# A change to a kernel

A Trainium2 kernel in Tile for eight cores. Each change is traced through the code before it is run; then its result is given, and at the end why.

## The inputs

From the reference program:

~~~python
kernel_name = 'mk_vit_tower_d1_tok_img768_r4_e8acd8'
~~~

The reference program's inputs, by name, type and shape, before any split over the cores:

~~~text
x: bfloat16 [64, 3, 224, 224]
L0_tok_freq_weight_h: bfloat16 [16]
L0_tok_freq_weight_w: bfloat16 [9]
L0_tok_proj_w: bfloat16 [192, 432]
L0_tok_proj_b: bfloat16 [192]
L0_tok_cls_token: bfloat16 [1, 1, 192]
L0_tok_position_embeddings: bfloat16 [1, 197, 192]
L0_attn_A_re: bfloat16 [192, 64]
L0_attn_A_im: bfloat16 [192, 64]
L0_attn_B_mat: bfloat16 [192, 64]
L0_attn_C_mat: bfloat16 [192, 64]
L0_attn_delta: bfloat16 [192]
L0_ffn_router_w: bfloat16 [192, 8]
L0_ffn_w_gate: bfloat16 [8, 192, 192]
L0_ffn_w_up: bfloat16 [8, 192, 192]
L0_ffn_w_down: bfloat16 [8, 192, 192]
L0_ffn_ws_gate: bfloat16 [192, 768]
L0_ffn_ws_up: bfloat16 [192, 768]
L0_ffn_ws_down: bfloat16 [768, 192]
L0_ffn_sg_w: bfloat16 [192, 1]
L0_ffn_sg_b: bfloat16 [1]
~~~

## The kernel

This version passes the check below. Parts that the changes do not touch are left out, as marked.

~~~python
import math
import ml_dtypes
import numpy as np
from concourse import bass, mybir
from concourse.libnrt import PhysicalAddress, get_dma_mask_from_physical, logical_to_physical_core_id
BF = mybir.dt.bfloat16
F32 = mybir.dt.float32
I32 = mybir.dt.int32
U32 = mybir.dt.uint32
A = mybir.AluOpType
ACTF = mybir.ActivationFunctionType
CORES = ("core_a", "core_b", "hbm")
GROUPS = [list(range(8))]
NB = 8
NP = 99
D = 192
# ... lines 17 to 27 left out
def _consts():
# ... lines 29 to 37 left out
    fw = np.concatenate([co, -si], axis=2) * valid[:, :, None, None]
    fw_ = fw.reshape(NP, -1)
    w = np.full((2, NP), 2.0 / n)
    w[0, 0] = w[1, NP - 1] = 1.0 / n
    ic = np.concatenate([co * w, -si * w], axis=2) * valid[:, :, None, None]
    c["fwic"] = _bf(np.concatenate([fw_, ic.transpose(3, 2, 1, 0).reshape(NP, -1)], axis=1))
# ... lines 44 to 51 left out
    kh, kw = np.arange(16)[:, None, None, None], np.arange(9)[None, :, None, None]
    ph, pw = np.arange(16)[None, None, :, None], np.arange(16)[None, None, None, :]
    g = np.cos(2 * np.pi * ((kh * ph + kw * pw) % 16) / 16) / 16
# ... lines 55 to 68 left out
    phs = np.concatenate(
        [
            np.broadcast_to(-0.25 * im, (128, 32)),
            np.broadcast_to(0.25 * im, (128, 7)),
            np.broadcast_to(0.25 + 0.25 * im, (128, 7)),
# ... lines 74 to 78 left out
    c["lp"] = np.ascontiguousarray(
        np.concatenate(
            [np.broadcast_to(lv, (128, 48)), phs, np.broadcast_to(np.arange(8.0), (128, 8))], axis=1
# ... lines 82 to 84 left out
def kernel(tc, ins, outs):
    nc = tc.nc
    ins = {k: v[tuple(slice(None) for _ in v.shape)] for k, v in ins.items()}
    out = outs[0]
    V, S, T, Pq = nc.vector, nc.scalar, nc.tensor, nc.gpsimd
    con = {k: nc.inline_tensor(v, name=f"c_{k}") for k, v in _consts().items()}
    from contextlib import ExitStack
    with ExitStack() as es:
        cp = es.enter_context(tc.sbuf_pool(name="cp", bufs=1))
        wk = es.enter_context(tc.sbuf_pool(name="wk", bufs=2))
        pa = es.enter_context(tc.psum_pool(name="pa", bufs=2))
        psa = es.enter_context(tc.psum_pool(name="psa", bufs=4))
        psy = es.enter_context(tc.psum_pool(name="psy", bufs=1))
        early = ExitStack()
        ep = early.enter_context(tc.sbuf_pool(name="ep", bufs=1))
        x = ins["x"]
        nat = ep.tile([24, 4, 2, 64], BF, name="nat")
        xh = ep.tile([112, 3, 3584], BF, name="xh")
        cb = cp.tile([128, 344], BF, name="cb")
        dlt = ep.tile([128, 24], BF, name="dlt")
        lp = cp.tile([128, 104], F32, name="lp")
        def ld(eng, o, i):
            eng.dma_start(out=o, in_=i)
        def ldnat(eng, i):
            src = ins[("L0_attn_A_re", "L0_attn_A_im", "L0_attn_B_mat", "L0_attn_C_mat")[i]]
            ld(eng, nat[:, i], src.unsqueeze(1).broadcast_to([24, 2, 64]))
        ld(nc.sync, lp[:], con["lp"][:, :])
# ... lines 112 to 115 left out
        ld(nc.sync, cb[:], con["cb"][:, :])
        ld(nc.scalar, dlt[:], ins["L0_attn_delta"][:].partition_broadcast(128))
        for c in range(3):
            ld(nc.sync, xh[:, c, :], x[:, c].rearrange("b (n p) w -> b n (p w)", n=14))
        idn = cb[:, 0:128]
        sel = cb[0:16, 128:344].rearrange("p (a b) -> p a b", a=3)
        io8 = lp[0:NP, 96:104]
# ... lines 123 to 126 left out
        ld(nc.gpsimd, pwn[:], ins["L0_tok_proj_w"].rearrange("(k p) f -> p k f", k=2))
        ld(nc.gpsimd, fwh[:, 0:1], ins["L0_tok_freq_weight_h"].unsqueeze(1))
        ld(nc.gpsimd, fwh[0:9, 1:2], ins["L0_tok_freq_weight_w"].unsqueeze(1))
        ld(nc.gpsimd, gm[:], con["g"][:, :].rearrange("p (a b) -> p a b", a=2))
        posb = cp.tile([NP, 2, D], F32, name="posb")
        posn = ep.tile([NP, 2, D], BF, name="posn")
        clsn = ep.tile([1, D], BF, name="clsn")
        pbb = ep.tile([NP, D], BF, name="pbb")
        pe = ins["L0_tok_position_embeddings"]
        V.memset(posn[:], 0.0)
        ld(nc.gpsimd, posn[0:98], pe[0, 0:196, :].rearrange("(p c) e -> p c e", c=2))
        ld(nc.gpsimd, posn[98:99, 0, :], pe[0, 196:197, :])
        ld(nc.gpsimd, clsn[:], ins["L0_tok_cls_token"][0])
        ld(nc.gpsimd, pbb[:], ins["L0_tok_proj_b"][:].partition_broadcast(NP))
        kd = ep.tile([64, 7, 4, NP], BF, name="kd")
        ld(nc.scalar, kd[:], con["kd"][:, :].rearrange("p (a b c) -> p a b c", a=7, b=4))
        fwic = cp.tile([NP, 2, 792], BF, name="fwic")
        ld(nc.sync, fwic[:], con["fwic"][:, :].rearrange("p (a b) -> p a b", a=2))
        fw = fwic[:, 0].rearrange("p (a b c) -> p a b c", a=2, b=4)
        ic = fwic[:, 1].rearrange("p (a b c) -> p a b c", a=4, b=2)
        rw = cp.tile([96, 2, 9], BF, name="rw")
        sgb = cp.tile([NP, 1], BF, name="sgb")
        ld(nc.scalar, rw[:, :, 0:8], ins["L0_ffn_router_w"].rearrange("(k p) e -> p k e", k=2))
        ld(nc.scalar, rw[:, :, 8:9], ins["L0_ffn_sg_w"].rearrange("(k p) e -> p k e", k=2))
        ld(nc.scalar, sgb[:], ins["L0_ffn_sg_b"][:].partition_broadcast(NP))
        wsg = cp.tile([96, 2, 768], BF, name="wsg")
        wsu = cp.tile([96, 2, 768], BF, name="wsu")
        wsd = cp.tile([128, 6, D], BF, name="wsd")
        weg = cp.tile([96, 2, 8, D], BF, name="weg")
        weu = cp.tile([96, 2, 8, D], BF, name="weu")
        wed = cp.tile([128, 12, D], BF, name="wed")
        ld(nc.sync, wsg[:], ins["L0_ffn_ws_gate"].rearrange("(k p) h -> p k h", k=2))
        ld(nc.sync, wsu[:], ins["L0_ffn_ws_up"].rearrange("(k p) h -> p k h", k=2))
        ld(nc.sync, wsd[:], ins["L0_ffn_ws_down"].rearrange("(m p) d -> p m d", p=128))
        every = cp.tile([NP, 8, 4, 24], BF, name="every")
        mine = ep.tile([NP, 4, 24], BF, name="mine")
        def tt(o, a, b, op, eng=V):
            eng.tensor_tensor(out=o, in0=a, in1=b, op=op)
        xt = cp.tile([128, 6, NB, 198], BF, name="xt")
        V.memset(xt[:, :, :, 0:1], 0.0)
        V.memset(xt[:, :, :, 197:198], 0.0)
        def reorder(c, eng):
            xr_ = ep.tile([112, 14, 256], BF, name="xr_", bufs=3)
            eng.tensor_copy(
                xr_[:].rearrange("p nw (ph pw) -> p nw ph pw", ph=16),
                xh[:, c, :].rearrange("p (ph nw pw) -> p nw ph pw", ph=16, nw=14),
            )
            return xr_
        def patch(c, xr_, engs):
            for n in range(4):
                hh, wh = n // 2, n % 2
                tps = psa.tile([128, 7, 112], BF, name="ps")
                for nw in range(7):
                    T.transpose(tps[:, nw, :], xr_[:, 7 * wh + nw, 128 * hh : 128 * hh + 128], idn[0:112, 0:112])
                dst = xt[:, 2 * c + hh, :, 1:197].rearrange("p b (h w) -> p b h w", w=14)[:, :, :, 7 * wh : 7 * wh + 7]
                sv = tps[:].rearrange("p w (b h) -> p b h w", b=8)
                if engs[n] is S:
                    S.copy(dst, sv)
                else:
                    engs[n].tensor_copy(dst, sv)
        with tc.manual_schedule():
            tp = psa.tile([128, 4, 24], BF, name="ps")
            for i in range(4):
                T.transpose(tp[:, i, :], nat[:, i].rearrange("p a b -> p (a b)"), idn[0:24, 0:24])
            pr = ep.tile([128, 4, 24], F32, name="pr")
            V.tensor_copy(pr[:], tp[:])
            dl = ep.tile([128, 24], F32, name="dl")
            V.tensor_copy(dl[:], dlt[:])
            sm = ep.tile([128, 16, 24], F32, name="sm")
            are, aim, bm, cm = (pr[:, i, :] for i in range(4))
            dr, di = sm[:, 0], sm[:, 1]
            tt(dr, dl[:], are, A.mult)
            V.scalar_tensor_tensor(out=di, in0=dl[:], scalar=1.0 / (2 * math.pi), in1=aim, op0=A.mult, op1=A.mult)
            th = ep.tile([128, 24, 48], F32, name="th")
            t2 = ep.tile([128, 24, 48], F32, name="t2")
            sn = th
            ex = ep.tile([128, 24, 39], F32, name="ex")
            MAGIC = 12582912.0
            ND = 16
            def angles(eng, d0, d1):
                n = d1 - d0
                o, o2 = th[:, d0:d1], t2[:, d0:d1]
                tt(o, di[:, d0:d1].unsqueeze(2).broadcast_to([128, n, 48]), lp[:, 0:48].unsqueeze(1).broadcast_to([128, n, 48]), A.mult, eng)
                tt(o, o, lp[:, 48:96].unsqueeze(1).broadcast_to([128, n, 48]), A.add, eng)
                eng.tensor_scalar(out=o2, in0=o, scalar1=MAGIC, scalar2=MAGIC, op0=A.add, op1=A.subtract)
                tt(o, o, o2, A.subtract, eng)
            tt(ex[:], dr.unsqueeze(2).broadcast_to([128, 24, 39]), lp[:, 0:39].unsqueeze(1).broadcast_to([128, 24, 39]), A.mult)
            S.activation(out=ex[:], in_=ex[:], func=ACTF.Exp)
            warm = ep.tile([128, 1], F32, name="warm")
            S.activation(out=warm[:], in_=lp[:, 0:1], func=ACTF.Silu)
            angles(Pq, ND, 24)
            angles(V, 0, ND)
            S.activation(out=sn[:], in_=th[:], func=ACTF.Sin, scale=6.283185)
            fps = psa.tile([72, 4], F32, name="ps")
            T.matmul(fps[:, 0:1], lhsT=sel[:, 0, :], rhs=fwh[:, 0:1], start=True, stop=True)
            T.matmul(fps[:, 1:2], lhsT=sel[:, 1, :], rhs=fwh[:, 0:1], start=True, stop=True)
            T.matmul(fps[:, 2:3], lhsT=sel[:, 2, :], rhs=fwh[:, 1:2], start=True, stop=True)
            pc = ep.tile([72, 3, 2, D], BF, name="pc")
            pps = []
            for hh in range(2):
                pp = psa.tile([72, 3, D], BF, name="ps")
                for c in range(3):
                    for e in range(2):
                        T.transpose(
                            pp[:, c, 96 * e : 96 * e + 96],
                            pwn[:, e, c * 144 + hh * 72 : c * 144 + hh * 72 + 72],
                            idn[0:96, 0:96],
                        )
                pps.append(pp)
            for hh in range(2):
                S.copy(pc[:, :, hh, :], pps[hh][:])
            hot = psy.tile([128, 344], F32, name="y0")
            for _ in range(20):
                T.matmul(hot[:], lhsT=idn, rhs=cb[:], start=True, stop=True)
            q, q2, w1, w2 = sm[:, 4], sm[:, 5], sm[:, 10], sm[:, 11]
            fs = ep.tile([72, 4], F32, name="fs")
            gh = ep.tile([72, 2, 2, 256], BF, name="gh")
            V.tensor_copy(fs[:, 0:3], fps[:, 0:3])
            tt(q, are, are, A.mult)
            V.tensor_scalar(out=fs[:, 0:2], in0=fs[:, 0:2], scalar1=fs[:, 2:3], scalar2=None, op0=A.mult)
            tt(q2, aim, aim, A.mult)
            for hh in range(2):
                V.tensor_scalar(out=gm[:, hh], in0=gm[:, hh], scalar1=fs[:, hh : hh + 1], scalar2=None, op0=A.mult)
            tt(q, q, q2, A.add)
            V.tensor_copy(gh[:, 0], gm[:])
            V.reciprocal(q, q)
            tt(gh[:, 1], gm[:], gh[:, 0], A.subtract)
            tt(q2, bm, cm, A.mult)
            xr0 = reorder(0, V)
            xr1 = reorder(1, Pq)
            tt(q, q, q2, A.mult)
            we = cp.tile([128, 6, D], BF, name="we")
            for kc in range(6):
                wp = psa.tile([128, D], F32, name="ps")
                for n, (hh, s_) in enumerate(((0, 0), (0, 1), (1, 0), (1, 1))):
                    T.matmul(
                        wp[:],
                        lhsT=gh[:, s_, hh, 128 * (kc % 2) : 128 * (kc % 2) + 128],
                        rhs=pc[:, kc // 2, hh, :],
                        start=(n == 0),
# ... lines 267 to 272 stand in the diff
            ar, ai, cr, ci, u1, u2 = (sm[:, i] for i in (2, 3, 6, 7, 8, 9))
            tt(ar, ex[:, :, 1], sn[:, :, 46], A.mult)
            tt(ai, ex[:, :, 1], sn[:, :, 47], A.mult)
            tt(xx[:], ex[:, :, 32:39], sn[:, :, 32:39], A.mult)
            V.tensor_scalar(out=ar, in0=ar, scalar1=-1.0, scalar2=None, op0=A.add)
            tt(u2, ai, aim, A.mult)
            tt(w1, ai, are, A.mult)
            tt(yy[:], ex[:, :, 32:39], sn[:, :, 39:46], A.mult)
            tt(u1, ar, are, A.mult)
            tt(w2, ar, aim, A.mult)
            tt(e2[:, 0:12], ex[:, 0:12, 0:32], sn[:, 0:12, 0:32], A.mult)
            tt(u1, u1, u2, A.add)
            tt(w1, w1, w2, A.subtract)
            tt(e2[:, 12:24], ex[:, 12:24, 0:32], sn[:, 12:24, 0:32], A.mult)
            tt(cr, u1, q, A.mult)
            tt(ci, w1, q, A.mult)
            tt(xx[:], xx[:], cr.unsqueeze(2).broadcast_to([128, 24, 7]), A.mult)
# ... lines 290 to 300 stand in the diff
                gz(j)
# ... lines 302 to 308 stand in the diff
                    T.matmul(kf[:, q_, :], lhsT=kd[:, l1, q_, :], rhs=ks[:, :, l1], start=(l1 == 0), stop=(l1 == 6))
            V.tensor_copy(mine[:], kf[:])
            with tc.collective(replica_groups=GROUPS, shared_outs=[every[:]], sems=1) as cc:
                (recv,) = cc.sems
# ... lines 313 to 540 stand in the diff
~~~

## The check

Each version is built for the chip and then run in the instruction-level simulator with its race detector on. The run must end, and the outputs must be finite and agree with the reference within bounds. A version can fail by a data race, a semaphore race, a deadlock, NaN or inf, wrong values, a read of memory that it has not written, or a refusal by the build. The simulator fills memory that was never written with NaN and refuses most reads of bytes that still belong to an earlier tile. Tile gives a tile its slot at its first write; tiles of one tag take their slots in the order in which the code first writes them, while other ready work may be reordered; a deadlock over slots is found when the kernel is built. The race detector takes semaphore waits and drains, with what follows from them, as order. Queue order serves between TensorE's matmuls and transposes, except in the row-tile case below; on another engine it does not order a compute instruction's write after an earlier compute instruction's read, whatever the distance. It also counts as data races, when nothing orders them, two engines on one PSUM bank and 32-partition quadrant, reads included; two matmuls from different row tiles of one tiling mode into one bank and quadrant; and two Pool instructions in which different Q7 cores both read or both write the same 16 partitions, the cores being counted from each operand's start partition. A wait on an engine's compute instruction covers its earlier compute instructions. Most reads of SBUF or PSUM bytes last written under another tensor's name are refused, padding included.

## Change 1, to the kernel above

~~~diff
--- before.py
+++ after.py
@@ -267,6 +267,7 @@
                         stop=(n == 3),
                     )
                 S.copy(we[:, kc, :], wp[:])
+            patch(0, xr0, (S, S, S, S))
             e2 = ep.tile([128, 24, 32], F32, name="e2")
             xx = ep.tile([128, 24, 7], F32, name="xx")
             yy = ep.tile([128, 24, 7], F32, name="yy")
@@ -290,11 +291,13 @@
             tt(yy[:], yy[:], ci.unsqueeze(2).broadcast_to([128, 24, 7]), A.mult)
             tt(xx[:], xx[:], yy[:], A.add)
             xr2 = reorder(2, V)
-            patch(0, xr0, (S, S, S, S))
+            patch(1, xr1, (S, V, S, V))
             kp = psa.tile([32, 24, 7], F32, name="ps")
             for d in range(24):
                 T.matmul(kp[:, d, :], lhsT=e2[:, d, :], rhs=xx[:, d, :], start=True, stop=True)
             G = [cp.tile([NP, 8, 768], BF, name=f"G{j}") for j in range(4)]
+            mhalf = cp.tile([NP, 4], F32, name="mhalf")
+            Pq.memset(mhalf[:], -0.5)
             def gz(j):
                 Pq.memset(G[j][:].rearrange("p a b -> p (a b)").bitcast(U32), 0)
             for j in range(3):
@@ -302,7 +305,9 @@
             ks = ep.tile([64, 24, 7], BF, name="ks")
             V.tensor_copy(ks[0:32], kp[:])
             tt(ks[32:64], kp[:], ks[0:32], A.subtract)
-            patch(1, xr1, (S, V, S, V))
+            patch(2, xr2, (V, S, V, S))
+            tt(posb[:], posn[:], pbb[:].unsqueeze(1).broadcast_to([NP, 2, D]), A.add)
+            tt(posb[0:1, 0, :], posn[0:1, 0, :], clsn[:], A.add)
             kf = psa.tile([NP, 4, 24], F32, name="ps")
             for q_ in range(4):
                 for l1 in range(7):
@@ -313,228 +318,278 @@
                 cc.remote_dma_broadcast_einops(every[:], mine[:], remote_sem=recv, repeat="R p q f -> S p R q f")
                 cc.wait_inc(recv, 16, acquire=[every[:]])
             gz(3)
-            patch(2, xr2, (V, S, V, S))
-            for k in range(2):
-                ld(nc.scalar, weg[:, k], ins["L0_ffn_w_gate"][:, 96 * k : 96 * k + 96, :].rearrange("e p h -> p e h"))
-                ld(nc.scalar, weu[:, k], ins["L0_ffn_w_up"][:, 96 * k : 96 * k + 96, :].rearrange("e p h -> p e h"))
-            ld(nc.scalar, wed[:], ins["L0_ffn_w_down"].rearrange("e h d -> (e h) d").rearrange("(m p) d -> p m d", p=128))
-            tt(posb[:], posn[:], pbb[:].unsqueeze(1).broadcast_to([NP, 2, D]), A.add)
-            tt(posb[0:1, 0, :], posn[0:1, 0, :], clsn[:], A.add)
-        kk = cp.tile([NP, 4, D], BF, name="kk")
-        V.tensor_copy(
-            kk[:].rearrange("p q (r f) -> p q r f", r=8), every[:].rearrange("p r q f -> p q r f")
-        )
-        h = cp.tile([NP, 2, NB, D], F32, name="h")
-        u = cp.tile([NP, 2, NB, D], BF, name="u")
-        mhalf = cp.tile([NP, 4], F32, name="mhalf")
-        Pq.memset(mhalf[:], -0.5)
-        def rstd(mv, need_nb, dve):
-            v = wk.tile([NP, 4], F32, name="nv")
-            (V if dve else Pq).tensor_scalar(out=v[:], in0=mv[:, :, 1], scalar1=1e-5, scalar2=None, op0=A.add)
-            y = wk.tile([NP, 4], F32, name="ny")
-            if dve:
-                yi = y[:].bitcast(I32)
-                V.tensor_scalar(out=yi, in0=v[:].bitcast(I32), scalar1=1, scalar2=None, op0=A.logical_shift_right)
-                V.tensor_scalar(out=yi, in0=yi, scalar1=-1, scalar2=1597463007, op0=A.mult, op1=A.add)
-                a = wk.tile([NP, 4], F32, name="na")
-                for _ in range(3):
-                    tt(a[:], y[:], y[:], A.mult)
-                    V.scalar_tensor_tensor(out=a[:], in0=a[:], scalar=-0.5, in1=v[:], op0=A.mult, op1=A.mult)
-                    V.scalar_tensor_tensor(out=y[:], in0=a[:], scalar=1.5, in1=y[:], op0=A.add, op1=A.mult)
-            else:
+            kk = cp.tile([NP, 4, D], BF, name="kk")
+            Pq.tensor_copy(kk[:].rearrange("p q (r f) -> p q r f", r=8), every[:].rearrange("p r q f -> p q r f"))
+            early.close()
+            lpool = es.enter_context(tc.sbuf_pool(name="late", bufs=1, reuse_waits="tile"))
+            h = cp.tile([NP, 2, NB, D], F32, name="h")
+            u = cp.tile([NP, 2, NB, D], BF, name="u")
+            gd = nc.dram_tensor("gd", [4, 8, 396], BF)
+            wgf, wuf = weg[:].rearrange("p k e h -> p k (e h)"), weu[:].rearrange("p k e h -> p k (e h)")
+            st_ = [{} for _ in range(4)]
+            def stats(j, mv, c, bb):
+                st = wk.tile([NP, 6], F32, name="st", bufs=4)
+                V.bn_stats(st[:], h[:, c, 2 * j + bb, :])
+                V.bn_aggr(mv[:, 2 * c + bb, :], st[:])
+            def rstd(mv):
+                v = wk.tile([NP, 4], F32, name="nv")
+                y = wk.tile([NP, 4], F32, name="ny")
+                nb = wk.tile([NP, 4], F32, name="nb")
+                Pq.tensor_scalar(out=v[:], in0=mv[:, :, 1], scalar1=1e-5, scalar2=None, op0=A.add)
                 tt(y[:], v[:], mhalf[:], A.pow, Pq)
-            if not need_nb:
-                return y, None
-            nb = wk.tile([NP, 4], F32, name="nb")
-            tt(nb[:], mv[:, :, 0], y[:], A.mult, Pq)
-            Pq.tensor_scalar(out=nb[:], in0=nb[:], scalar1=-1.0, scalar2=None, op0=A.mult)
-            return y, nb
-        def norm(j, dst, nact):
-            mv = wk.tile([NP, 4, 2], F32, name="mv")
-            for i in range(4):
-                c, bb = i // 2, 2 * j + i % 2
-                st = wk.tile([NP, 6], F32, name="st")
-                V.bn_stats(st[:], h[:, c, bb, :])
-                V.bn_aggr(mv[:, i, :], st[:])
-            y, nb = rstd(mv, nact > 0, j == 0)
-            for i in range(4):
-                c, bb = i // 2, 2 * j + i % 2
-                if i < nact:
+                tt(nb[:], mv[:, :, 0], y[:], A.mult, Pq)
+                Pq.tensor_scalar(out=nb[:], in0=nb[:], scalar1=-1.0, scalar2=None, op0=A.mult)
+                return y, nb
+            def apply(j, ln, dst, i, eng):
+                c, bb = i // 2, i % 2
+                mv, (y, nb) = ln
+                if eng is S:
                     S.activation(
-                        out=dst(c, i % 2), in_=h[:, c, bb, :], func=ACTF.Identity, scale=y[:, i : i + 1], bias=nb[:, i : i + 1]
+                        out=dst, in_=h[:, c, 2 * j + bb, :], func=ACTF.Identity, scale=y[:, i : i + 1], bias=nb[:, i : i + 1]
                     )
                 else:
-                    V.tensor_scalar(
-                        out=dst(c, i % 2), in0=h[:, c, bb, :], scalar1=mv[:, i, 0:1], scalar2=y[:, i : i + 1], op0=A.subtract, op1=A.mult
+                    eng.tensor_scalar(
+                        out=dst, in0=h[:, c, 2 * j + bb, :], scalar1=y[:, i : i + 1], scalar2=nb[:, i : i + 1], op0=A.mult, op1=A.add
                     )
-        def tok(j):
-            for b in (2 * j, 2 * j + 1):
-                hp = psa.tile([NP, 2, D], F32, name="ps")
-                for c in range(2):
-                    for kc in range(6):
-                        T.matmul(
-                            hp[:, c, :],
-                            lhsT=xt[:, kc, b, :].rearrange("p (l c) -> p c l", c=2)[:, c, :],
-                            rhs=we[:, kc, :],
-                            start=(kc == 0),
-                            stop=(kc == 5),
-                        )
-                tt(h[:, :, b, :], hp[:], posb[:], A.add)
-            norm(j, lambda c, bb: u[:, c, 2 * j + bb, :], 4 if j else 0)
-        def conv(j):
-            uf = lpool.tile([NP, 4, 2, D], BF, name="uf", bufs=2)
-            for q_ in range(4):
-                up = pa.tile([NP, 2, D], F32, name="pa")
-                for c in range(2):
-                    T.matmul(up[:], lhsT=fw[:, c, q_, :], rhs=u[:, c, 2 * j : 2 * j + 2, :], start=(c == 0), stop=(c == 1))
-                S.copy(uf[:, q_], up[:])
-            yf = lpool.tile([NP, 4, 2, D], BF, name="yf", bufs=2)
-            tm = lpool.tile([NP, 4, 2, D], BF, name="tm", bufs=2)
-            def kb(i):
-                return kk[:, i, :].unsqueeze(1).broadcast_to([NP, 2, D])
-            for f in range(2):
-                tt(yf[:, f], uf[:, f], kb(f), A.mult)
-                tt(tm[:, f], uf[:, 2 + f], kb(2 + f), A.mult)
-                tt(yf[:, f], yf[:, f], tm[:, f], A.subtract, V if f == 0 or j == 0 else Pq)
-                tt(yf[:, 2 + f], uf[:, f], kb(2 + f), A.mult)
-                tt(tm[:, 2 + f], uf[:, 2 + f], kb(f), A.mult)
-                tt(yf[:, 2 + f], yf[:, 2 + f], tm[:, 2 + f], A.add, V if f == 0 or j == 0 else Pq)
-            for c in range(2):
-                yp = pa.tile([NP, 2, D], F32, name="pa")
-                for q_ in range(4):
-                    T.matmul(yp[:], lhsT=ic[:, q_, c, :], rhs=yf[:, q_], start=(q_ == 0), stop=(q_ == 3))
-                tt(h[:, c, 2 * j : 2 * j + 2, :], h[:, c, 2 * j : 2 * j + 2, :], yp[:], A.add)
-        gd = nc.dram_tensor("gd", [4, 8, 396], BF)
-        gbs, xns, als = {}, {}, {}
-        def route(j):
-            xn = lpool.tile([NP, 4, D], BF, name="xn", bufs=2)
-            norm(j, lambda c, bb: xn[:, 2 * bb + c, :], 2 if j else 0)
-            xp = pa.tile([96, 2, 4, 100], BF, name="pa")
-            for t in range(4):
-                for k in range(2):
-                    T.transpose(xp[:, k, t, 0:NP], xn[:, t, 96 * k : 96 * k + 96], idn[0:NP, 0:NP])
-            xnt = lpool.tile([96, 2, 4, NP], BF, name="xnt", bufs=4)
-            V.tensor_copy(xnt[:], xp[:, :, :, 0:NP])
-            lg = pa.tile([NP, 4, 9], F32, name="pa")
-            for t in range(4):
-                for k in range(2):
-                    T.matmul(lg[:, t, :], lhsT=xnt[:, k, t, :], rhs=rw[:, k, :], start=(k == 0), stop=(k == 1))
-            L = wk.tile([NP, 4, 9], F32, name="L")
-            V.tensor_copy(L[:], lg[:])
-            m8 = wk.tile([NP, 4, 8], F32, name="m8")
-            i8 = wk.tile([NP, 4, 8], U32, name="i8")
-            for t in range(4):
-                V.max(m8[:, t, :], L[:, t, 0:8])
-                V.max_index(i8[:, t, :], m8[:, t, :], L[:, t, 0:8])
-            fi = wk.tile([NP, 4, 2], F32, name="fi")
-            V.tensor_copy(fi[:], i8[:, :, 0:2])
-            th2 = wk.tile([NP, 4, 2], F32, name="th2")
-            tt(th2[:, :, 0], m8[:, :, 0], m8[:, :, 1], A.subtract)
-            tt(th2[:, :, 1], L[:, :, 8], sgb[:].broadcast_to([NP, 4]), A.add)
-            S.activation(out=th2[:], in_=th2[:], func=ACTF.Tanh, scale=0.5)
-            al = wk.tile([NP, 4, 4], F32, name="al", bufs=4)
-            Pq.tensor_scalar(out=al[:, :, 0], in0=th2[:, :, 1], scalar1=0.5, scalar2=0.5, op0=A.mult, op1=A.add)
-            Pq.tensor_scalar(out=al[:, :, 1], in0=th2[:, :, 1], scalar1=-0.25, scalar2=0.25, op0=A.mult, op1=A.add)
-            tt(al[:, :, 2], th2[:, :, 0], al[:, :, 1], A.mult, Pq)
-            tt(al[:, :, 3], al[:, :, 1], al[:, :, 2], A.subtract, Pq)
-            tt(al[:, :, 2], al[:, :, 1], al[:, :, 2], A.add, Pq)
-            g9 = wk.tile([NP, 4, 8], BF, name="g9")
-            oh = wk.tile([NP, 2, 4, 8], F32, name="oh")
-            iob = io8.unsqueeze(1).broadcast_to([NP, 4, 8])
-            for s in range(2):
-                tt(oh[:, s], iob, fi[:, :, s : s + 1].broadcast_to([NP, 4, 8]), A.is_equal)
-                tt(oh[:, s], oh[:, s], al[:, :, 2 + s : 3 + s].broadcast_to([NP, 4, 8]), A.mult, Pq)
-            tt(g9[:], oh[:, 0], oh[:, 1], A.add, Pq)
-            gp = pa.tile([8, 4, 100], BF, name="pa")
-            for t in range(4):
-                T.transpose(gp[:, t, 0:NP], g9[:, t, :], idn[0:NP, 0:NP])
-            gt = wk.tile([8, 396], BF, name="gt")
-            V.tensor_copy(gt[:].rearrange("p (a b) -> p a b", a=4), gp[:, :, 0:NP])
-            nc.sync.dma_start(out=gd[j], in_=gt[:])
-            gb = lpool.tile([128, 12, 396], BF, name="gb", bufs=2)
-            def grow(e0, n, step):
-                return bass.AP(tensor=gd, offset=(j * 8 + e0) * 396, ap=[[0, 128], [step * 396, n], [1, 396]])
-            trip = gb[:, 0:12].rearrange("p (a b) c -> p a b c", b=3)
-            nc.sync.dma_start(out=trip[:, :, 0], in_=grow(0, 4, 2))
-            nc.sync.dma_start(out=trip[:, :, 2], in_=grow(1, 4, 2))
-            nc.sync.dma_start(out=trip[0:64, :, 1], in_=bass.AP(tensor=gd, offset=(j * 8) * 396, ap=[[0, 64], [2 * 396, 4], [1, 396]]))
-            nc.sync.dma_start(out=trip[64:128, :, 1], in_=bass.AP(tensor=gd, offset=(j * 8 + 1) * 396, ap=[[0, 64], [2 * 396, 4], [1, 396]]))
-            gbs[j], xns[j], als[j] = gb, xnt, al
-        wgf, wuf = weg[:].rearrange("p k e h -> p k (e h)"), weu[:].rearrange("p k e h -> p k (e h)")
-        def ffn(j):
-            gb, xnt, al = gbs[j], xns[j], als[j]
-            xr = xnt[:].rearrange("p k t l -> p k (t l)")
-            for ph, chunks in enumerate(
-                ([(wsg[:], wsu[:], wsd, m) for m in range(6)], [(wgf, wuf, wed, m) for m in range(12)])
-            ):
-                yp = [psy.tile([NP, 2, D], F32, name=f"y{b}") for b in range(2)]
-                for n, (wg, wu, wd, m) in enumerate(chunks):
-                    gp_, up_ = psa.tile([128, 396], F32, name="ps"), psa.tile([128, 396], F32, name="ps")
-                    for dst, w in ((gp_, wg), (up_, wu)):
+            def stage_a(j, pool, tag):
+                d = st_[j]
+                def tok(bb):
+                    b = 2 * j + bb
+                    if bb == 0:
+                        d["mv"] = wk.tile([NP, 4, 2], F32, name="mv")
+                    hp = pool.tile([NP, 2, D], F32, name=tag)
+                    for c in range(2):
+                        for kc in range(6):
+                            T.matmul(
+                                hp[:, c, :],
+                                lhsT=xt[:, kc, b, :].rearrange("p (l c) -> p c l", c=2)[:, c, :],
+                                rhs=we[:, kc, :],
+                                start=(kc == 0),
+                                stop=(kc == 5),
+                            )
+                    tt(h[:, :, b, :], hp[:], posb[:], A.add)
+                    for c in range(2):
+                        stats(j, d["mv"], c, bb)
+                def ln1():
+                    d["ln"] = (d["mv"], rstd(d["mv"]))
+                def unorm():
+                    for i in range(4):
+                        apply(j, d["ln"], u[:, i // 2, 2 * j + i % 2, :], i, S if i % 2 == 0 or j >= 2 else V)
+                def dft(f):
+                    if f == 0:
+                        d["uf"] = lpool.tile([NP, 4, 2, D], BF, name="uf", bufs=2)
+                        d["yf"] = lpool.tile([NP, 4, 2, D], BF, name="yf", bufs=2)
+                        d["tm"] = lpool.tile([NP, 4, 2, D], BF, name="tm", bufs=2)
+                    for q_ in (f, 2 + f):
+                        up = pool.tile([NP, 2, D], F32, name=tag)
+                        for c in range(2):
+                            T.matmul(up[:], lhsT=fw[:, c, q_, :], rhs=u[:, c, 2 * j : 2 * j + 2, :], start=(c == 0), stop=(c == 1))
+                        S.copy(d["uf"][:, q_], up[:])
+                def cmul(f):
+                    uf, yf, tm = d["uf"], d["yf"], d["tm"]
+                    def kb(i):
+                        return kk[:, i, :].unsqueeze(1).broadcast_to([NP, 2, D])
+                    e = V if j < 2 else Pq
+                    tt(yf[:, f], uf[:, f], kb(f), A.mult)
+                    tt(tm[:, f], uf[:, 2 + f], kb(2 + f), A.mult)
+                    tt(yf[:, 2 + f], uf[:, f], kb(2 + f), A.mult)
+                    tt(tm[:, 2 + f], uf[:, 2 + f], kb(f), A.mult)
+                    tt(yf[:, f], yf[:, f], tm[:, f], A.subtract, e)
+                    tt(yf[:, 2 + f], yf[:, 2 + f], tm[:, 2 + f], A.add, e)
+                def inv(c):
+                    if c == 0:
+                        d["mv"] = wk.tile([NP, 4, 2], F32, name="mv")
+                    yp = pool.tile([NP, 2, D], F32, name=tag)
+                    for q_ in range(4):
+                        T.matmul(yp[:], lhsT=ic[:, q_, c, :], rhs=d["yf"][:, q_], start=(q_ == 0), stop=(q_ == 3))
+                    hs = h[:, c, 2 * j : 2 * j + 2, :]
+                    tt(hs, hs, yp[:], A.add)
+                    for bb in range(2):
+                        stats(j, d["mv"], c, bb)
+                def ln2():
+                    d["ln"] = (d["mv"], rstd(d["mv"]))
+                def xnorm():
+                    d["xn"] = lpool.tile([NP, 4, D], BF, name="xn", bufs=2)
+                    for i in range(4):
+                        apply(j, d["ln"], d["xn"][:, 2 * (i % 2) + i // 2, :], i, S if i < 2 else V)
+                def xtr():
+                    xp = pa.tile([96, 2, 4, 100], BF, name="pa")
+                    for t in range(4):
                         for k in range(2):
-                            T.matmul(dst[:], lhsT=w[:, k, 128 * m : 128 * m + 128], rhs=xr[:, k, :], start=(k == 0), stop=(k == 1))
-                    sg = lpool.tile([128, 396], BF, name="sg", bufs=3)
-                    S.activation(out=sg[:], in_=gp_[:], func=ACTF.Silu)
-                    hd = lpool.tile([128, 396], BF, name="hd", bufs=4)
-                    tt(hd[:], up_[:], sg[:], A.mult)
-                    if ph == 1:
-                        hg = lpool.tile([128, 396], BF, name="hg", bufs=4)
-                        tt(hg[:], hd[:], gb[:, m, :], A.mult, Pq if m % 3 != 2 else V)
-                        hd = hg
+                            T.transpose(xp[:, k, t, 0:NP], d["xn"][:, t, 96 * k : 96 * k + 96], idn[0:NP, 0:NP])
+                    d["xnt"] = lpool.tile([96, 2, 4, NP], BF, name="xnt", bufs=4)
+                    S.copy(d["xnt"][:], xp[:, :, :, 0:NP])
+                def router():
+                    xnt = d["xnt"]
+                    lg = pa.tile([NP, 4, 9], F32, name="pa")
                     for t in range(4):
-                        T.matmul(
-                            yp[t // 2][:, t % 2, :],
-                            lhsT=hd[:, 99 * t : 99 * t + 99],
-                            rhs=wd[:, m, :],
-                            start=(n == 0 and t % 2 == 0),
-                            stop=(n == len(chunks) - 1),
-                            skip_group_check=True,
-                        )
-                if ph == 0:
+                        for k in range(2):
+                            T.matmul(lg[:, t, :], lhsT=xnt[:, k, t, :], rhs=rw[:, k, :], start=(k == 0), stop=(k == 1))
+                    L = wk.tile([NP, 4, 9], F32, name="L")
+                    V.tensor_copy(L[:], lg[:])
+                    m8 = wk.tile([NP, 4, 8], F32, name="m8")
+                    i8 = d["i8"] = wk.tile([NP, 4, 8], U32, name="i8")
+                    for t in range(4):
+                        V.max(m8[:, t, :], L[:, t, 0:8])
+                    th2 = d["th2"] = wk.tile([NP, 4, 2], F32, name="th2")
+                    tt(th2[:, :, 0], m8[:, :, 0], m8[:, :, 1], A.subtract)
+                    tt(th2[:, :, 1], L[:, :, 8], sgb[:].broadcast_to([NP, 4]), A.add)
+                    S.activation(out=th2[:], in_=th2[:], func=ACTF.Tanh, scale=0.5)
+                    for t in range(4):
+                        V.max_index(i8[:, t, :], m8[:, t, :], L[:, t, 0:8])
+                def gates():
+                    th2 = d["th2"]
+                    fi = wk.tile([NP, 4, 2], F32, name="fi")
+                    V.tensor_copy(fi[:], d["i8"][:, :, 0:2])
+                    oh = wk.tile([NP, 2, 4, 8], F32, name="oh")
+                    for s_ in range(2):
+                        tt(oh[:, s_], io8.unsqueeze(1).broadcast_to([NP, 4, 8]), fi[:, :, s_ : s_ + 1].broadcast_to([NP, 4, 8]), A.is_equal)
+                    al = d["al"] = lpool.tile([NP, 4, 4], F32, name="al", bufs=4)
+                    Pq.tensor_scalar(out=al[:, :, 1], in0=th2[:, :, 1], scalar1=-0.25, scalar2=0.25, op0=A.mult, op1=A.add)
+                    Pq.tensor_scalar(out=al[:, :, 0], in0=th2[:, :, 1], scalar1=0.5, scalar2=0.5, op0=A.mult, op1=A.add)
+                    tt(al[:, :, 2], th2[:, :, 0], al[:, :, 1], A.mult, Pq)
+                    tt(al[:, :, 3], al[:, :, 1], al[:, :, 2], A.subtract, Pq)
+                    tt(al[:, :, 2], al[:, :, 1], al[:, :, 2], A.add, Pq)
+                    for s_ in range(2):
+                        tt(oh[:, s_], oh[:, s_], al[:, :, 2 + s_ : 3 + s_].broadcast_to([NP, 4, 8]), A.mult, Pq)
+                    g9 = d["g9"] = wk.tile([NP, 4, 8], BF, name="g9")
+                    tt(g9[:], oh[:, 0], oh[:, 1], A.add, Pq)
+                def gsend():
+                    gp = pa.tile([8, 4, 100], BF, name="pa")
+                    for t in range(4):
+                        T.transpose(gp[:, t, 0:NP], d["g9"][:, t, :], idn[0:NP, 0:NP])
+                    gt = wk.tile([8, 396], BF, name="gt")
+                    S.copy(gt[:].rearrange("p (a b) -> p a b", a=4), gp[:, :, 0:NP])
+                    nc.sync.dma_start(out=gd[j], in_=gt[:])
+                def gload():
+                    gb = d["gb"] = lpool.tile([128, 12, 396], BF, name="gb", bufs=2)
+                    def grow(e0, n, np_=128):
+                        return bass.AP(tensor=gd, offset=(j * 8 + e0) * 396, ap=[[0, np_], [2 * 396, n], [1, 396]])
+                    trip = gb[:].rearrange("p (a b) c -> p a b c", b=3)
+                    nc.sync.dma_start(out=trip[:, :, 0], in_=grow(0, 4))
+                    nc.sync.dma_start(out=trip[0:64, :, 1], in_=grow(0, 4, 64))
+                    nc.sync.dma_start(out=trip[64:128, :, 1], in_=grow(1, 4, 64))
+                    nc.sync.dma_start(out=trip[:, :, 2], in_=grow(1, 4))
+                return [
+                    lambda: tok(0), lambda: tok(1), ln1, unorm, lambda: dft(0),
+                    lambda: (dft(1), cmul(0)), lambda: cmul(1), lambda: inv(0), lambda: inv(1),
+                    ln2, xnorm, xtr, router, gates, gsend, gload,
+                ]
+            LAG = 3
+            CH = [(wsg[:], wsu[:], wsd, m, 0) for m in range(6)] + [(wgf, wuf, wed, m, 1) for m in range(12)]
+            pend = []
+            hold = [0]
+            yt = {}
+            outs_ = {}
+            def up_part(j, n):
+                wg, wu, wd, m, ph = CH[n]
+                d = st_[j]
+                xr = d["xnt"][:].rearrange("p k t l -> p k (t l)")
+                gp_, up_ = psa.tile([128, 396], F32, name="ps"), psa.tile([128, 396], F32, name="ps")
+                for dst, w in ((gp_, wg), (up_, wu)):
+                    for k in range(2):
+                        T.matmul(dst[:], lhsT=w[:, k, 128 * m : 128 * m + 128], rhs=xr[:, k, :], start=(k == 0), stop=(k == 1))
+                sg = lpool.tile([128, 396], BF, name="sg", bufs=3)
+                S.activation(out=sg[:], in_=gp_[:], func=ACTF.Silu)
+                hd = lpool.tile([128, 396], BF, name="hd", bufs=6)
+                tt(hd[:], up_[:], sg[:], A.mult)
+                if ph == 1:
+                    hg = lpool.tile([128, 396], BF, name="hg", bufs=6)
+                    tt(hg[:], hd[:], d["gb"][:, m, :], A.mult, Pq if m % 3 != 2 else V)
+                    hd = hg
+                pend.append((j, n, hd))
+            def down_part():
+                j, n, hd = pend.pop(0)
+                wg, wu, wd, m, ph = CH[n]
+                first, last = n in (0, 6), n in (5, 17)
+                if first:
+                    yt[0] = [psy.tile([NP, 2, D], F32, name=f"y{b}") for b in range(2)]
+                yp = yt[0]
+                for t in range(4):
+                    T.matmul(
+                        yp[t // 2][:, t % 2, :],
+                        lhsT=hd[:, 99 * t : 99 * t + 99],
+                        rhs=wd[:, m, :],
+                        start=(first and t % 2 == 0),
+                        stop=last,
+                        skip_group_check=True,
+                    )
+                if n == 5:
                     for t in range(4):
                         hs = h[:, t % 2, 2 * j + t // 2, :]
                         V.scalar_tensor_tensor(
-                            out=hs, in0=yp[t // 2][:, t % 2, :], scalar=al[:, t, 0:1], in1=hs, op0=A.mult, op1=A.add
+                            out=hs, in0=yp[t // 2][:, t % 2, :], scalar=st_[j]["al"][:, t, 0:1], in1=hs, op0=A.mult, op1=A.add
                         )
-            o = lpool.tile([NP, 2, 2, D], BF, name="o", bufs=4)
-            for b in range(2):
-                tt(o[:, b], yp[b][:], h[:, :, 2 * j + b, :], A.add)
-            return o
-        def send(cc, j, o):
-            of = o[:].rearrange("p b c e -> p (b c e)")
-            for arm in tc.SwitchCoreId([mybir.EngineType.Pool], n=128):
-                rank = arm.logical % 8
-                root = arm.logical - rank
-                if rank == 0:
-                    if j == 0:
-                        cc.wait_entry_barrier(synchronizes=[g[:] for g in G])
-                    n = 0
-                    for r in range(1, 8):
-                        m = get_dma_mask_from_physical(logical_to_physical_core_id(root + r), int(arm))
-                        n += bin(m).count("1")
-                    cc.wait_inc(cc.sems[j], n, acquire=[G[j][:]])
-                else:
-                    dst = logical_to_physical_core_id(root)
-                    pa = PhysicalAddress.from_phys(dst)
-                    m = get_dma_mask_from_physical(int(arm), dst)
-                    cc.remote_dma(G[j][:, rank], of, remote_sem=cc.sems[j], pid=pa.pnc, routing_id=pa.rid, dma_engine_mask=m)
-            for b in range(2):
-                bb = 2 * j + b
-                eng = nc.sync if b == 0 else nc.scalar
-                ov = out[:, :, :].rearrange("(r b) l e -> b r l e", b=NB)[bb]
-                eng.dma_start(out=ov[0, 0:196].rearrange("(p c) e -> p (c e)", c=2), in_=o[0:98, b].rearrange("p c e -> p (c e)"))
-                eng.dma_start(out=ov[0, 196:197], in_=o[98:99, b, 0])
-                eng.dma_start(
-                    out=ov[1:8, 0:196].rearrange("r (p c) e -> p r (c e)", c=2), in_=G[j][0:98, 1:8, 384 * b : 384 * b + 384]
-                )
-                eng.dma_start(out=ov[1:8, 196:197].rearrange("r l e -> l r e"), in_=G[j][98:99, 1:8, 384 * b : 384 * b + 192])
-        early.close()
-        lpool = es.enter_context(tc.sbuf_pool(name="late", bufs=1, reuse_waits="tile"))
-        with tc.collective(replica_groups=GROUPS, shared_outs=[g[:] for g in G], sems=4) as cc:
-            for j in range(4):
-                tok(j)
-                conv(j)
-                route(j)
-            for j in range(4):
-                o = ffn(j)
-                send(cc, j, o)
+                if n == 17:
+                    o = outs_[j] = lpool.tile([NP, 2, 2, D], BF, name="o", bufs=4)
+                    for b in range(2):
+                        tt(o[:, b], yp[b][:], h[:, :, 2 * j + b, :], A.add)
+                return last
+            def drain(limit):
+                if hold[0]:
+                    hold[0] -= 1
+                    return
+                n = 0
+                while len(pend) > limit and n < 2:
+                    n += 1
+                    if down_part():
+                        hold[0] = 1
+                        return
+            def send(cc, j):
+                o = outs_[j]
+                of = o[:].rearrange("p b c e -> p (b c e)")
+                for arm in tc.SwitchCoreId([mybir.EngineType.Pool], n=128):
+                    rank = arm.logical % 8
+                    root = arm.logical - rank
+                    if rank == 0:
+                        if j == 0:
+                            cc.wait_entry_barrier(synchronizes=[g[:] for g in G])
+                        n = 0
+                        for r in range(1, 8):
+                            m = get_dma_mask_from_physical(logical_to_physical_core_id(root + r), int(arm))
+                            n += bin(m).count("1")
+                        cc.wait_inc(cc.sems[j], n, acquire=[G[j][:]])
+                    else:
+                        dst = logical_to_physical_core_id(root)
+                        pad = PhysicalAddress.from_phys(dst)
+                        m = get_dma_mask_from_physical(int(arm), dst)
+                        cc.remote_dma(G[j][:, rank], of, remote_sem=cc.sems[j], pid=pad.pnc, routing_id=pad.rid, dma_engine_mask=m)
+                for b in range(2):
+                    bb = 2 * j + b
+                    ov = out[:, :, :].rearrange("(r b) l e -> b r l e", b=NB)[bb]
+                    eng = nc.sync
+                    eng.dma_start(out=ov[0, 0:196].rearrange("(p c) e -> p (c e)", c=2), in_=o[0:98, b].rearrange("p c e -> p (c e)"))
+                    eng.dma_start(out=ov[0, 196:197], in_=o[98:99, b, 0])
+                    eng.dma_start(
+                        out=ov[1:8, 0:196].rearrange("r (p c) e -> p r (c e)", c=2), in_=G[j][0:98, 1:8, 384 * b : 384 * b + 384]
+                    )
+                    eng.dma_start(out=ov[1:8, 196:197].rearrange("r l e -> l r e"), in_=G[j][98:99, 1:8, 384 * b : 384 * b + 192])
+            with tc.collective(replica_groups=GROUPS, shared_outs=[g[:] for g in G], sems=4) as cc:
+                a0, a1 = stage_a(0, psa, "ps"), stage_a(1, psa, "ps")
+                nxt = {0: stage_a(2, pa, "pa"), 1: stage_a(3, pa, "pa")}
+                for k in range(len(a0)):
+                    a0[k]()
+                    if k == 4:
+                        for k in range(2):
+                            ld(nc.scalar, weg[:, k], ins["L0_ffn_w_gate"][:, 96 * k : 96 * k + 96, :].rearrange("e p h -> p e h"))
+                            ld(nc.scalar, weu[:, k], ins["L0_ffn_w_up"][:, 96 * k : 96 * k + 96, :].rearrange("e p h -> p e h"))
+                        ld(nc.scalar, wed[:], ins["L0_ffn_w_down"].rearrange("e h d -> (e h) d").rearrange("(m p) d -> p m d", p=128))
+                    if k >= 1 and k <= 11:
+                        a1[k - 1]()
+                rest = a1[11:]
+                for j in range(4):
+                    steps = nxt.get(j, [])
+                    for n in range(18):
+                        up_part(j, n)
+                        if j == 0 and n < len(rest):
+                            rest[n]()
+                        elif n >= (len(rest) if j == 0 else 1) and steps:
+                            steps.pop(0)()
+                        drain(LAG)
+                        if j > 0 and n == 6:
+                            send(cc, j - 1)
+                    while steps:
+                        steps.pop(0)()
+                while pend:
+                    drain(0)
+                send(cc, 3)
~~~

### Trace

1. The diff, in order.
- Hunk 1 and hunk 2: `patch(0, …)` and `patch(1, …)` move earlier (tag `ps` in `psa`, tile `xt`). `mhalf` [99,4] F32 moves up with its Pool memset.
- Hunk 3: `patch(2, …)` and the two `posb` adds move before `kf`.
- Hunk 4a: expert weight loads leave this place. `kk` is copied on Pool, and `early.close()`, `lpool`, `h`, `u` and `gd` now sit inside `manual_schedule`.
- Hunk 4b: `tok`, `conv` and `route` become `stage_a`, a list of 16 steps. `rstd` keeps one Pool path. `ffn` becomes `up_part` and `down_part` with `pend`.
- Hunk 4c: `send` puts its output DMAs on `nc.sync`. A driver loop interleaves `a0`, `a1`, then `rest` and `nxt`.

2. The moved patches. Does `patch(2, xr2, …)` read a tile before it is written? `xr2 = reorder(2, V)` stands in the hunk above it, and `xr_` has bufs=3 for three tiles. Each `ps` tile is copied out directly after its seven transposes, so no later-written line holds a slot. This closes.

3. `posb` and `mhalf`. `posn`, `pbb` and `clsn` are loaded near the top, and the one-row add follows the full add on the same rows. `mhalf` is memset before any `rstd`. Both close on those lines.

4. `kk` on Pool: SBUF operands of the same 99 partitions, start partition 0, no PSUM. The copy follows `cc.wait_inc(recv, 16, acquire=[every[:]])`. The Trainium skill says GpSimd core k serves its own 16 partitions for ordinary work, so equal starts keep each core on its own rows. Legal.

5. PSUM readers. `S.copy(d["xnt"][:], …)`, `S.copy(gt…)` and the V adds read PSUM; no Pool instruction does. The `e = Pq` operations in `cmul` take `yf` and `tm`, both in SBUF. This closes.

6. The pending queue. Does `hd` or `hg` run out of its six slots? After warming up, `pend` grows to 4 and drains to 3. After a `last`, `hold` skips once: 4 stays, the next trip makes 5, and two drains return it to 3. At most five tiles wait. `y0` and `y1` have one slot each; the adds after n=5 and n=17 are written before the next `first` allocates. This closes.

7. `gb`, bufs=2. j=0 and j=1 take the two slots; j=2 loads after the n=17 trip of j=0. For j=1, step index 15 (`gload` of j=3) runs at n=16, one trip before `up_part(1, 17)` reads `gb` of j=1 at m=11. Is that a cycle? The load sits on the sync queue and awaits a V multiply. That V multiply needs TensorE and ScalarE results and nothing queued on sync behind this load; the next sync work is `send(cc, 1)`. With engines as separate streams no cycle is printed. Whether a manual schedule would treat this as a slot deadlock is not shown, so it stays a lesser risk.

8. The driver loop by hand. `for k in range(len(a0))` runs k=0..15, and a1 is to trail by one.
- k=0: `a0[0]` = `tok(0)` of group 0.
- k=1: `a0[1]`, then `a1[0]` = `tok(0)` of group 1.
- k=2: `a0[2]` = `ln1`, then `a1[1]` = `tok(1)`.
- k=3: `a0[3]` = `unorm` of group 0, then `a1[2]` = `ln1`.
- k=4: `a0[4]` = `dft(0)`, then the branch `if k == 4:` with `for k in range(2):` inside it.

9. Does the inner loop disturb the outer index? It binds the same Python name in the same function, and no comprehension or nested function encloses it. After it, k is 1. The next test, `if k >= 1 and k <= 11:`, is true, so `a1[k - 1]()` calls `a1[0]`, not `a1[3]`. The outer iterator then sets k=5 and calls `a1[4]`. Across the loop the a1 indices are 0, 1, 2, 0, 4, 5, …, 10. Index 3 is never called, and `rest = a1[11:]` does not hold it.

10. What the repeat does. The second `tok(0)` of group 1 recomputes `h[:, :, 2, :]` with the same value and takes a third `mv` tile, into the slot of group 0's first `mv`, whose reader `ln1` ran at k=2. Harmless; no slot cycle. `inv(0)` later replaces that `mv`.

11. What the omission does. `a1[3]` is `unorm` of j=1, the only writer of `u[:, i // 2, 2 * j + i % 2, :]` for j=1, hence of batches 2 and 3. The other `unorm` calls cover batches 0,1 (j=0), 4,5 (j=2) and 6,7 (j=3). At k=5 `a1[4]` = `dft(0)` with j=1 issues `T.matmul(up[:], lhsT=fw[:, c, q_, :], rhs=u[:, c, 2 * j : 2 * j + 2, :], …)`, that is `u[:, c, 2:4, :]`. Is there any other writer? `u` is a fresh tile `cp.tile([NP, 2, NB, D], BF, name="u")` with no memset. Group 0 gave it a slot at k=3, but only batches 0 and 1 were written. No line fills 2:4.

12. Consequence. The moving operand of the first group-1 DFT matmul is never-written SBUF: NaN by the simulator's fill, or another tensor's bytes if the space was used before. With NaN, `uf`, `yf` and `h` of batches 2 and 3 would follow.

13. Remaining places. `nxt` steps: for j=0, n=5..17 run 13 steps of group 2 and the `while steps` tail the last three. For j=1, n=1..16 run all 16 of group 3. Both groups get their `unorm`. `send(cc, j-1)` at n=6 follows `outs_[j-1]`, which is set within the first trips of group j as `pend` drains. These close.

14. Weighing. The unwritten half of `u` is read on every schedule and every core, at the first group-1 DFT. The `gb` order in step 7 is only a possible build complaint. Forecast: the run stops at a read of memory never written, with NaN the other face of the same fault.

Verdict before the run: it reads memory that it has not written, or goes out of bounds (chance of passing: 3 in 100).

### Result

The version read memory that it had not written, or went out of bounds.

~~~text
concourse.bass_interp.WorkerFailure: Worker process crashed during simulation: 1 (exit code 1), 2 (exit code 1), 3 (exit code 1), 4 (exit code 1), 5 (exit code 1), 6 (exit code 1), 7 (exit code 1)
Worker 1 raised RuntimeError: Attempt to read data for sbuf tensor u_507 (id: 56) accessed memory that's uninitialized
(The other workers' errors are in this exception's `raised`, and on stderr.)
~~~

## Trying a fix

Steps 9 to 11 found this fault. The message's sbuf tensor `u_507` is most likely the tile `u`: `for k in range(2):` leaves k at 1, so `a1[0]` runs again in place of `a1[3]`, `unorm` of group 1, and worker 1 reads batches 2 and 3 unwritten. The inner loop needs its own index.

~~~diff
--- before.py
+++ after.py
@@ -571,7 +571,7 @@
                     a0[k]()
                     if k == 4:
-                        for k in range(2):
-                            ld(nc.scalar, weg[:, k], ins["L0_ffn_w_gate"][:, 96 * k : 96 * k + 96, :].rearrange("e p h -> p e h"))
-                            ld(nc.scalar, weu[:, k], ins["L0_ffn_w_up"][:, 96 * k : 96 * k + 96, :].rearrange("e p h -> p e h"))
+                        for kh in range(2):
+                            ld(nc.scalar, weg[:, kh], ins["L0_ffn_w_gate"][:, 96 * kh : 96 * kh + 96, :].rearrange("e p h -> p e h"))
+                            ld(nc.scalar, weu[:, kh], ins["L0_ffn_w_up"][:, 96 * kh : 96 * kh + 96, :].rearrange("e p h -> p e h"))
                         ld(nc.scalar, wed[:], ins["L0_ffn_w_down"].rearrange("e h d -> (e h) d").rearrange("(m p) d -> p m d", p=128))
                     if k >= 1 and k <= 11:
~~~

With `kh` inside, k stays 4 and `a1[3]` runs before `a1[4]`, so every batch of `u` is written before its first DFT matmul reads it. No tile, byte or semaphore count is added. What remains is a fault that the early stop hid: the order of `gb` slots under the manual schedule, the `send` of group j-1 in the middle of group j, or a race of Pool instructions. The build already passed, which lowers the slot risk. Chance of passing: 77 in 100.

The patched version passed the check.

The pass confirms the rename: `a1[3]` runs before `a1[4]`, and none of the hidden faults the forecast feared stops the check. It does not show that `gb` order or `send` placement is safe beyond this version, and the patched version was not run on a chip. The patch cures the fault, adds no order and gives up nothing of the change. Renaming the outer index at its uses would serve too.

## Why change 1 failed

The deciding rule is Python's name binding, seen in the code: a `for` statement assigns its variable in the enclosing function, and the outer loop assigns it again only at its own next pass. What lies between sees the inner loop's last value. Before the change these loads stood in no driver loop, and `norm` wrote each group's part of `u` in `tok(j)`, called before `conv(j)`.

A chip would be harmed too: by the code, group 1 would transform whatever bytes lay in `u`, and batches 2 and 3 would come out wrong (not run).

The trace in hindsight. The forecast was right. Steps 8, 9 and 11 decided it, and they hold: the call sequence recounts correctly, and the message confirms a read of unwritten SBUF, though it gives no range.

The count in step 7 stands: for j=1 the steps pop from n=1, so index 15 runs at n=16, and the load of j=3 takes the slot of j=1, of whose readers only `up_part(1, 17)` (m=11) is still to be written. One phrase is false: the "unwritten half of `u`" in step 14 is batches 2 and 3 of eight, a quarter. The forecast does not turn on it.

The lesser doubt of step 7 was about the builder. The failing version already got through the build, and the patched version has the same order and passes, which settles it for the check.

To carry over. When a loop is nested inside a driver loop that uses its index after the nested block, check whether the inner loop rebinds that name, and list which steps are then called twice or never.
